# Hybrid-layer kernel: attention steps reordered, output halves crossed in `inter`/`intra`, attention pool cut to one buffer by default, and the first feed-forward norm moved into the attention tail

A Trainium2 kernel in Tile, reviewed for correctness before it was run.

## The reference

~~~python
import numpy as np
import jax
import jax.numpy as jnp
def _softmax(x, axis=-1):
    return jax.nn.softmax(x, axis=axis)
def _gelu(x):
    return jax.nn.gelu(x, approximate=True)
def _silu(x):
    return jax.nn.silu(x)
def _sigmoid(x):
    return jax.nn.sigmoid(x)
def _layernorm(x, axis=-1, eps=1e-05):
    m = jnp.mean(x, axis=axis, keepdims=True)
    v = jnp.var(x, axis=axis, keepdims=True)
    return (x - m) / jnp.sqrt(v + eps)
def _scatter_add(tgt, idx, src, axis=0):
    return tgt.at[idx].add(src)
def _segment_sum(src, seg, n):
    return jax.ops.segment_sum(src, seg, n)
kernel_name = 'mk_hybrid_d1_jaxref_r4_f2905c'
def setup_inputs(seed: int=0):
    np.random.seed(seed)
    _w = jnp.asarray
    def _L0_attn_a_setup():
        import jax, jax.numpy as jnp
        import numpy as np
        DIM = 256
        EPS = 1e-12
        def _rmsnorm(x, gamma):
            norm = jnp.sqrt(jnp.sum(x * x, axis=-1, keepdims=True))
            scale = jnp.asarray(np.sqrt(x.shape[-1]), x.dtype)
            return x / jnp.maximum(norm, EPS) * scale * gamma
        key = jax.random.key(seed)
        k1, k2, k3 = jax.random.split(key, 3)
        b, n, d = (2, 1024, DIM)
        x = jax.random.normal(k1, (b, n, d), dtype=jnp.float32)
        w_qkva = jax.random.normal(k2, (3 * d, d), dtype=jnp.float32) * (1.0 / np.sqrt(d))
        gamma = jnp.ones((d,), dtype=jnp.float32)
        return {'x': x, 'gamma': gamma, 'w_qkva': w_qkva}
    _L0_attn_a_in = _L0_attn_a_setup()
    def _L0_attn_b_setup():
        import jax, jax.numpy as jnp
        import numpy as np
        B, T, D = (2, 512, 256)
        H, DK, DV = (16, 64, 64)
        def _hla(x, W_q, W_k, W_v, W_o):
            b, t, _ = x.shape
            q = (x @ W_q).reshape(b, t, H, DK).transpose(1, 0, 2, 3)
            k = (x @ W_k).reshape(b, t, H, DK).transpose(1, 0, 2, 3)
            v = (x @ W_v).reshape(b, t, H, DV).transpose(1, 0, 2, 3)
            S_K0 = jnp.zeros((b, H, DK, DK), x.dtype)
            C_QV0 = jnp.zeros((b, H, DK, DV), x.dtype)
            G0 = jnp.zeros((b, H, DK, DV), x.dtype)
            def step(carry, qkv):
                S_K, C_QV, G = carry
                q_t, k_t, v_t = qkv
                k_C = jnp.einsum('bhk,bhkv->bhv', k_t, C_QV)
                G = G + k_t[..., :, None] * k_C[..., None, :]
                S_K = S_K + k_t[..., :, None] * k_t[..., None, :]
                C_QV = C_QV + q_t[..., :, None] * v_t[..., None, :]
                S_C = jnp.einsum('bhkj,bhjv->bhkv', S_K, C_QV)
                o_t = jnp.einsum('bhk,bhkv->bhv', q_t, S_C - G)
                return ((S_K, C_QV, G), o_t)
            _, outs = jax.lax.scan(step, (S_K0, C_QV0, G0), (q, k, v))
            out = outs.transpose(1, 0, 2, 3).reshape(b, t, H * DV)
            return out @ W_o
        key = jax.random.key(seed)
        ks = jax.random.split(key, 5)
        scale = 0.1 * (6.0 / (D + D)) ** 0.5
        return {'x': jax.random.normal(ks[0], (B, T, D), dtype=jnp.float32), 'W_q': jax.random.normal(ks[1], (D, H * DK), dtype=jnp.float32) * scale, 'W_k': jax.random.normal(ks[2], (D, H * DK), dtype=jnp.float32) * scale, 'W_v': jax.random.normal(ks[3], (D, H * DV), dtype=jnp.float32) * scale, 'W_o': jax.random.normal(ks[4], (H * DV, D), dtype=jnp.float32) * scale}
    _L0_attn_b_in = _L0_attn_b_setup()
    def _L0_ffn_setup():
        import jax, jax.numpy as jnp
        import numpy as np
        EMB = 256
        FF = 4 * EMB
        def _ternary(w):
            scale = jnp.maximum(jnp.mean(jnp.abs(w)), 1e-08)
            w_t = jnp.clip(jnp.round(w / scale), -1.0, 1.0)
            return w + jax.lax.stop_gradient(w_t - w)
        key = jax.random.key(seed)
        kx, k1, k2, kb1, kb2 = jax.random.split(key, 5)
        x = jax.random.normal(kx, (4, 512, EMB), dtype=jnp.float32)
        lim1 = 1.0 / np.sqrt(EMB)
        lim2 = 1.0 / np.sqrt(FF)
        W1 = jax.random.uniform(k1, (FF, EMB), jnp.float32, -lim1, lim1)
        b1 = jax.random.uniform(kb1, (FF,), jnp.float32, -lim1, lim1)
        W2 = jax.random.uniform(k2, (EMB, FF), jnp.float32, -lim2, lim2)
        b2 = jax.random.uniform(kb2, (EMB,), jnp.float32, -lim2, lim2)
        return {'x': x, 'W1': W1, 'b1': b1, 'W2': W2, 'b2': b2}
    _L0_ffn_in = _L0_ffn_setup()
    _d = {'L0_attn_a_x': _L0_attn_a_in['x'], 'L0_attn_a_gamma': _L0_attn_a_in['gamma'], 'L0_attn_a_w_qkva': _L0_attn_a_in['w_qkva'], 'L0_attn_b_W_q': _L0_attn_b_in['W_q'], 'L0_attn_b_W_k': _L0_attn_b_in['W_k'], 'L0_attn_b_W_v': _L0_attn_b_in['W_v'], 'L0_attn_b_W_o': _L0_attn_b_in['W_o'], 'L0_ffn_W1': _L0_ffn_in['W1'], 'L0_ffn_b1': _L0_ffn_in['b1'], 'L0_ffn_W2': _L0_ffn_in['W2'], 'L0_ffn_b2': _L0_ffn_in['b2']}
    _x0 = _d['L0_attn_a_x']
    _d['L0_attn_a_x'] = jax.random.normal(jax.random.fold_in(jax.random.key(seed), 1), (2, 2048, 256), dtype=_x0.dtype)
    del _x0
    return _d
def reference(L0_attn_a_x, L0_attn_a_gamma, L0_attn_a_w_qkva, L0_attn_b_W_q, L0_attn_b_W_k, L0_attn_b_W_v, L0_attn_b_W_o, L0_ffn_W1, L0_ffn_b1, L0_ffn_W2, L0_ffn_b2):
    def _L0_attn_a_ref(x, gamma, w_qkva):
        import jax, jax.numpy as jnp
        import numpy as np
        DIM = 256
        EPS = 1e-12
        def _rmsnorm(x, gamma):
            norm = jnp.sqrt(jnp.sum(x * x, axis=-1, keepdims=True))
            scale = jnp.asarray(np.sqrt(x.shape[-1]), x.dtype)
            return x / jnp.maximum(norm, EPS) * scale * gamma
        d = x.shape[-1]
        xn = _rmsnorm(x, gamma)
        qkva = jnp.einsum('bnd,ed->bne', xn, w_qkva)
        q, kv, a = (qkva[..., :d], qkva[..., d:2 * d], qkva[..., 2 * d:])
        a = jax.nn.sigmoid(a)
        def binary_operator(e_i, e_j):
            a_i, kv_i = e_i
            a_j, kv_j = e_j
            return (a_j * a_i, a_j * kv_i + kv_j)
        _, kv_scan = jax.lax.associative_scan(binary_operator, (a, kv), axis=1)
        return q * kv_scan
    def _L0_attn_b_ref(x, W_q, W_k, W_v, W_o):
        import jax, jax.numpy as jnp
        import numpy as np
        B, T, D = (2, 512, 256)
        H, DK, DV = (16, 64, 64)
        def _hla(x, W_q, W_k, W_v, W_o):
            b, t, _ = x.shape
            q = (x @ W_q).reshape(b, t, H, DK).transpose(1, 0, 2, 3)
            k = (x @ W_k).reshape(b, t, H, DK).transpose(1, 0, 2, 3)
            v = (x @ W_v).reshape(b, t, H, DV).transpose(1, 0, 2, 3)
            S_K0 = jnp.zeros((b, H, DK, DK), x.dtype)
            C_QV0 = jnp.zeros((b, H, DK, DV), x.dtype)
            G0 = jnp.zeros((b, H, DK, DV), x.dtype)
            def step(carry, qkv):
                S_K, C_QV, G = carry
                q_t, k_t, v_t = qkv
                k_C = jnp.einsum('bhk,bhkv->bhv', k_t, C_QV)
                G = G + k_t[..., :, None] * k_C[..., None, :]
                S_K = S_K + k_t[..., :, None] * k_t[..., None, :]
                C_QV = C_QV + q_t[..., :, None] * v_t[..., None, :]
                S_C = jnp.einsum('bhkj,bhjv->bhkv', S_K, C_QV)
                o_t = jnp.einsum('bhk,bhkv->bhv', q_t, S_C - G)
                return ((S_K, C_QV, G), o_t)
            _, outs = jax.lax.scan(step, (S_K0, C_QV0, G0), (q, k, v))
            out = outs.transpose(1, 0, 2, 3).reshape(b, t, H * DV)
            return out @ W_o
        return _hla(x, W_q, W_k, W_v, W_o)
    def _L0_ffn_ref(x, W1, b1, W2, b2):
        import jax, jax.numpy as jnp
        import numpy as np
        EMB = 256
        FF = 4 * EMB
        def _ternary(w):
            scale = jnp.maximum(jnp.mean(jnp.abs(w)), 1e-08)
            w_t = jnp.clip(jnp.round(w / scale), -1.0, 1.0)
            return w + jax.lax.stop_gradient(w_t - w)
        h = jnp.einsum('bsd,fd->bsf', x, _ternary(W1)) + b1
        h = jax.nn.gelu(h, approximate=False)
        out = jnp.einsum('bsf,df->bsd', h, _ternary(W2)) + b2
        return out
    x = L0_attn_a_x
    x = x + _L0_attn_a_ref(_layernorm(x, axis=-1), L0_attn_a_gamma, L0_attn_a_w_qkva)
    x = x + _L0_ffn_ref(_layernorm(x, axis=-1), L0_ffn_W1, L0_ffn_b1, L0_ffn_W2, L0_ffn_b2)
    x = x + _L0_attn_b_ref(_layernorm(x, axis=-1), L0_attn_b_W_q, L0_attn_b_W_k, L0_attn_b_W_v, L0_attn_b_W_o)
    x = x + _L0_ffn_ref(_layernorm(x, axis=-1), L0_ffn_W1, L0_ffn_b1, L0_ffn_W2, L0_ffn_b2)
    return x
_drawn_inputs = setup_inputs
def setup_inputs(seed=0):
    import zlib
    import numpy as np
    out = dict(_drawn_inputs(seed))
    spreads = {'L0_attn_a_gamma': (1.0, 0.2)}
    factors = {'L0_ffn_b1': 8.0, 'L0_ffn_b2': 200.0}
    for name, (base, spread) in spreads.items():
        noise = np.random.default_rng([zlib.crc32(name.encode()), seed]).standard_normal(out[name].shape)
        drawn = base * np.exp(spread * noise) if base else spread * noise
        out[name] = jnp.asarray(drawn.astype(out[name].dtype))
    for name, factor in factors.items():
        out[name] = (out[name] * factor).astype(out[name].dtype)
    return out
~~~

## The kernel before

This version passed the check below.

~~~python
from contextlib import ExitStack
import concourse.bass as bass
import concourse.tile as tile
from concourse import mybir
from concourse.masks import make_identity, make_upper_triangular
from concourse._compat import with_exitstack
FP = mybir.dt.float32
AF = mybir.ActivationFunctionType
ALU = mybir.AluOpType
AX = mybir.AxisListType
P = 128
B, T, D = 2, 2048, 256
ND = D // P
FF = 4 * D
NF = FF // P
H, DK = 16, 64
NPR = H * DK // P
NCH = B * T // P
CPB = T // P
BC = 4
BT = BC * P
NBLK = T // BT
CH = 64
HC = 2
HT = HC * P
LN_EPS = 1e-5
RMS_EPS = 1e-12
@with_exitstack
def tile_hybrid_kernel(
    ctx: ExitStack,
    tc: tile.TileContext,
    x: bass.AP,
    gamma: bass.AP,
    wqkva_t: bass.AP,
    w_q: bass.AP,
    w_k: bass.AP,
    w_v: bass.AP,
    w_o: bass.AP,
    w1_t: bass.AP,
    b1: bass.AP,
    w2_t: bass.AP,
    b2: bass.AP,
    out: bass.AP,
):
    nc = tc.nc
    xf = x.rearrange("b t d -> (b t) d")
    of = out.rearrange("b t d -> (b t) d")
    const = ctx.enter_context(tc.tile_pool(name="const", bufs=1))
    psum = ctx.enter_context(tc.tile_pool(name="psum", bufs=8, space=bass.MemoryType.PSUM))
    def bank(shape, name):
        return psum.tile(shape, FP, tag="ps", name=name)
    x_sb = const.tile([P, NCH, D], FP, name="x_sb")
    wqkva = const.tile([P, ND, 3 * D], FP, name="wqkva")
    gam = const.tile([P, ND], FP, name="gam")
    b1_sb = const.tile([P, NF], FP, name="b1_sb")
    b2_sb = const.tile([P, D], FP, name="b2_sb")
    w1 = const.tile([P, ND, FF], FP, name="w1")
    w2 = const.tile([P, NF, D], FP, name="w2")
    wq = const.tile([P, ND, H * DK], FP, name="wq")
    wk = const.tile([P, ND, H * DK], FP, name="wk")
    wv = const.tile([P, ND, H * DK], FP, name="wv")
    wo = const.tile([P, NPR, D], FP, name="wo")
    blocks = [b * CPB + k * BC for k in range(NBLK) for b in range(B)]
    def rows(ap, g0, n):
        return ap[g0 * P : (g0 + n) * P, :].rearrange("(c p) d -> p c d", p=P)
    for g0 in blocks:
        nc.sync.dma_start(out=x_sb[:, g0 : g0 + BC, :], in_=rows(xf, g0, BC))
    nc.gpsimd.dma_start(out=wqkva, in_=wqkva_t.rearrange("(c p) e -> p c e", p=P))
    nc.gpsimd.dma_start(out=gam, in_=gamma)
    nc.gpsimd.dma_start(out=w1, in_=w1_t.rearrange("(c p) e -> p c e", p=P))
    nc.gpsimd.dma_start(out=w2, in_=w2_t.rearrange("(c p) e -> p c e", p=P))
    nc.gpsimd.dma_start(out=b1_sb, in_=b1)
    nc.gpsimd.dma_start(out=b2_sb, in_=b2.partition_broadcast(P))
    for w_sb, w_in in ((wq, w_q), (wk, w_k), (wv, w_v), (wo, w_o)):
        nc.gpsimd.dma_start(out=w_sb, in_=w_in.rearrange("(c p) e -> p c e", p=P))
    ident = const.tile([P, P], FP, name="ident")
    make_identity(nc, ident)
    mask = const.tile([P, P], FP, name="mask")
    make_upper_triangular(nc, mask, val=1.0, diag=False)
    nc.gpsimd.affine_select(
        out=mask, in_=mask, compare_op=ALU.not_equal, fill=1.0, base=0,
        pattern=[[-1, P]], channel_multiplier=1,
    )
    mask2 = const.tile([P, CH], FP, name="mask2")
    for c in range(2):
        r = slice(c * CH, (c + 1) * CH)
        nc.gpsimd.tensor_copy(mask2[r, :], mask[r, r])
    ones = const.tile([P, P], FP, name="ones")
    nc.vector.memset(ones, 1.0)
    mhalf = const.tile([P, BC], FP, name="mhalf")
    nc.gpsimd.memset(mhalf, -0.5)
    def normed(pool, g0, n, rms=False):
        st = pool.tile([P, n, 6], FP, tag="st", name=f"st{g0}")
        mv = pool.tile([P, n, 2], FP, tag="mv", name=f"mv{g0}")
        rs = pool.tile([P, n], FP, tag="rs", name=f"rs{g0}")
        for c in range(n):
            nc.vector.bn_stats(st[:, c, :], x_sb[:, g0 + c, :])
            nc.vector.bn_aggr(mv[:, c, :], st[:, c, :])
        var = mv[:, :, 1]
        nc.gpsimd.tensor_scalar_add(rs, var, LN_EPS)
        nc.gpsimd.tensor_tensor(rs, rs, mhalf[:, :n], ALU.pow)
        if rms:
            ss = pool.tile([P, n], FP, tag="ss", name=f"ss{g0}")
            nc.gpsimd.tensor_tensor(ss, var, rs, ALU.mult)
            nc.gpsimd.tensor_tensor(ss, ss, rs, ALU.mult)
            nc.gpsimd.tensor_scalar(ss, ss, float(D), RMS_EPS * RMS_EPS, ALU.mult, ALU.max)
            nc.gpsimd.tensor_tensor(ss, ss, mhalf[:, :n], ALU.pow)
            nc.gpsimd.tensor_scalar_mul(ss, ss, float(D) ** 0.5)
            nc.gpsimd.tensor_tensor(rs, rs, ss, ALU.mult)
        xn = pool.tile([P, n, D], FP, tag="xn", name=f"xn{g0}")
        for c in range(n):
            nc.vector.tensor_scalar(
                xn[:, c, :], x_sb[:, g0 + c, :], mv[:, c, 0:1], rs[:, c : c + 1],
                ALU.subtract, ALU.mult,
            )
        xnT = pool.tile([P, ND, n * P], FP, tag="xnT", name=f"xnT{g0}")
        for d in range(ND):
            pt = bank([P, n * P], f"pt{g0}_{d}")
            for c in range(n):
                nc.tensor.transpose(
                    pt[:, c * P : (c + 1) * P], xn[:, c, d * P : (d + 1) * P], ident
                )
            if rms:
                nc.scalar.activation(xnT[:, d, :], pt, AF.Copy, scale=gam[:, d : d + 1])
            else:
                nc.scalar.copy(xnT[:, d, :], pt)
        return xnT
    def ternary(pool, w, name):
        wf = w.rearrange("p c e -> p (c e)")
        n = wf.shape[1]
        part = pool.tile([P, n // 64], FP, tag="part", name=f"part_{name}")
        nc.vector.tensor_reduce(
            part, wf.rearrange("p (a e) -> p a e", e=64), AX.X, ALU.add, apply_absolute_value=True
        )
        tot = pool.tile([P, 1], FP, tag="tot", name=f"tot_{name}")
        nc.vector.tensor_reduce(tot, part, AX.X, ALU.add)
        pm = bank([P, 1], f"pm_{name}")
        nc.tensor.matmul(pm, lhsT=ones, rhs=tot, start=True, stop=True)
        hs = pool.tile([P, 1], FP, tag="hs", name=f"hs_{name}")
        nc.vector.tensor_scalar(hs, pm, 1.0 / (P * n), 1e-8, ALU.mult, ALU.max)
        nc.vector.tensor_scalar_mul(hs, hs, 0.5)
        nhs = pool.tile([P, 1], FP, tag="nhs", name=f"nhs_{name}")
        nc.vector.tensor_scalar_mul(nhs, hs, -1.0)
        t = pool.tile([P, n], FP, tag="t", name=f"t_{name}")
        nc.vector.tensor_scalar(t, wf, hs, None, ALU.is_gt)
        nc.vector.scalar_tensor_tensor(t, wf, nhs, t, ALU.is_lt, ALU.subtract)
        nc.vector.tensor_tensor(t, wf, t, ALU.add)
        nc.vector.tensor_tensor(wf, wf, t, ALU.subtract)
    def scan_block(pool, g0, last):
        xnT = normed(pool, g0, BC, rms=True)
        for e in range(ND):
            ps = []
            for part in (2, 1, 0):
                pq = bank([P, BT], f"pq{g0}_{e}_{part}")
                col = part * D + e * P
                for d in range(ND):
                    nc.tensor.matmul(
                        pq, lhsT=wqkva[:, d, col : col + P], rhs=xnT[:, d, :],
                        start=(d == 0), stop=(d == ND - 1),
                    )
                ps.append(pq)
            pa, pkv, pq = ps
            a = pool.tile([P, BT], FP, tag="a", name=f"a{g0}_{e}")
            nc.scalar.activation(a, pa, AF.Sigmoid)
            sc = pool.tile([P, BT], FP, tag="sc", bufs=6, name=f"sc{g0}_{e}")
            before = last.get(e)
            nc.vector.tensor_tensor_scan(
                sc, a, pkv, 0.0 if before is None else before[:, BT - 1 : BT], ALU.mult, ALU.add
            )
            last[e] = sc
            y = pool.tile([P, BT], FP, tag="y", name=f"y{g0}_{e}")
            nc.vector.tensor_tensor(y, sc, pq, ALU.mult)
            py = bank([P, BC, P], f"py{g0}_{e}")
            for c in range(BC):
                nc.tensor.transpose(py[:, c, :], y[:, c * P : (c + 1) * P], ident)
            xs = x_sb[:, g0 : g0 + BC, e * P : (e + 1) * P]
            nc.vector.tensor_tensor(xs, xs, py, ALU.add)
    def ffn_block(pool, g0, store):
        xnT = normed(pool, g0, BC)
        hT = pool.tile([P, NF, BT], FP, tag="hT", name=f"hT{g0}")
        for f in range(NF):
            ph = bank([P, BT], f"ph{g0}_{f}")
            for d in range(ND):
                nc.tensor.matmul(
                    ph, lhsT=w1[:, d, f * P : (f + 1) * P], rhs=xnT[:, d, :],
                    start=(d == 0), stop=(d == ND - 1),
                )
            nc.scalar.activation(hT[:, f, :], ph, AF.Gelu, bias=b1_sb[:, f : f + 1])
        for c in range(0, BC, 2):
            po = bank([P, 2, D], f"po{g0}_{c}")
            for j in range(2):
                for f in range(NF):
                    nc.tensor.matmul(
                        po[:, j, :], lhsT=hT[:, f, (c + j) * P : (c + j + 1) * P], rhs=w2[:, f, :],
                        start=(f == 0), stop=(f == NF - 1),
                    )
            ob = pool.tile([P, 2, D], FP, tag="ob", name=f"ob{g0}_{c}")
            nc.vector.tensor_tensor(
                ob, po, b2_sb.unsqueeze(1).to_broadcast([P, 2, D]), ALU.add
            )
            xs = x_sb[:, g0 + c : g0 + c + 2, :]
            nc.gpsimd.tensor_tensor(xs, xs, ob, ALU.add)
        if store:
            nc.sync.dma_start(out=rows(of, g0, BC), in_=x_sb[:, g0 : g0 + BC, :])
    def attention(pool, state):
        halves = [slice(0, CH), slice(CH, P)]
        def feats(h, p):
            return slice(p * P + h * DK, p * P + (h + 1) * DK)
        steps = [(b, n) for n in range(CPB) for b in range(B)]
        d = [dict() for _ in steps]
        before = {}
        cur = {}
        def norm(s):
            b, n = steps[s]
            if n % HC == 0:
                cur[b] = normed(pool, b * CPB + n, HC)
            d[s]["xnT"] = cur[b]
            d[s]["o"] = (n % HC) * P
        def project_q(s):
            b, n = steps[s]
            if n % HC == 0:
                xnT = d[s]["xnT"]
                qT = pool.tile([P, NPR, HT], FP, tag="qT", bufs=2, name=f"qT{b}_{n}")
                for p0 in range(0, NPR, 2):
                    pq = bank([P, 2, HT], f"hq{b}_{n}_{p0}")
                    for j in range(2):
                        for e in range(ND):
                            nc.tensor.matmul(
                                pq[:, j, :], lhsT=wq[:, e, (p0 + j) * P : (p0 + j + 1) * P],
                                rhs=xnT[:, e, :], start=(e == 0), stop=(e == ND - 1),
                            )
                    nc.scalar.copy(qT[:, p0 : p0 + 2, :], pq)
                cur[b, "q"] = qT
            o = d[s]["o"]
            d[s]["qT"] = cur[b, "q"][:, :, o : o + P]
        def project(s, w, nm):
            b, n = steps[s]
            o = d[s]["o"]
            t = pool.tile([P, H * DK], FP, tag=nm, name=f"{nm}{b}_{n}")
            for h in range(2):
                pk = bank([P, 512], f"h{nm}{b}_{n}_{h}")
                for e in range(ND):
                    nc.tensor.matmul(
                        pk, lhsT=d[s]["xnT"][:, e, o : o + P], rhs=w[:, e, h * 512 : (h + 1) * 512],
                        start=(e == 0), stop=(e == ND - 1),
                    )
                nc.scalar.copy(t[:, h * 512 : (h + 1) * 512], pk)
            d[s][nm] = t
        def turned(src, s, nm):
            b, n = steps[s]
            t = pool.tile([P, NPR, P], FP, tag=nm, name=f"{nm}{b}_{n}")
            for g in range(2):
                pt = bank([P, 4, P], f"h{nm}{b}_{n}_{g}")
                for j in range(4):
                    nc.tensor.transpose(pt[:, j, :], src(4 * g + j), ident)
                nc.vector.tensor_copy(t[:, 4 * g : 4 * g + 4, :], pt)
            d[s][nm] = t
        mask8 = mask2.unsqueeze(1).to_broadcast([P, NPR, CH])
        def products(s, left, nm):
            b, n = steps[s]
            banks = [bank([P, NPR, CH], f"h{nm}{b}_{n}_{h}") for h in range(2)]
            for p in range(NPR):
                for c in range(2):
                    for h in range(2):
                        nc.tensor.matmul(
                            banks[h][halves[c], p, :], lhsT=d[s][left][halves[h], p, halves[c]],
                            rhs=d[s]["qT"][halves[h], p, halves[c]], start=True, stop=True,
                        )
            d[s][nm] = []
            for h in range(2):
                pm = pool.tile([P, NPR, CH], FP, tag=f"{nm}{h}", name=f"{nm}{b}_{n}_{h}")
                nc.vector.tensor_tensor(pm, banks[h], mask8, ALU.mult)
                d[s][nm].append(pm)
        def inter(s, sums, nm):
            b, n = steps[s]
            banks = [bank([P, NPR, CH], f"h{nm}{b}_{n}_{c}") for c in range(2)]
            for c in range(2):
                if d[s][sums][c] is None:
                    continue
                for p in range(NPR):
                    for h in range(2):
                        nc.tensor.matmul(
                            banks[c][halves[h], p, :], lhsT=d[s][sums][c][halves[h], p, :],
                            rhs=d[s]["qT"][halves[h], p, halves[c]],
                            start=(p == 0), stop=False, skip_group_check=True,
                        )
            d[s][nm + "b"] = banks
        def intra(s, sums, nat, pm, nm):
            b, n = steps[s]
            banks = d[s][nm + "b"]
            for p in range(NPR):
                for c in range(2):
                    for h in range(2):
                        nc.tensor.matmul(
                            banks[c][halves[h], p, :], lhsT=d[s][nat][halves[c], feats(h, p)],
                            rhs=d[s][pm][h][halves[c], p, :],
                            start=(d[s][sums][c] is None and p == 0), stop=True,
                            skip_group_check=True,
                        )
            t = pool.tile([P, NPR, P], FP, tag=nm, name=f"{nm}{b}_{n}")
            for c in range(2):
                nc.scalar.copy(t[:, :, halves[c]], banks[c])
            d[s][nm] = t
        def update(s, left, right, sums):
            b, n = steps[s]
            prev = before.get((b, sums))
            last = n == CPB - 1
            banks = [bank([P, NPR, DK], f"h{sums}{b}_{n}_{c}") for c in range(1 if last else 2)]
            for p in range(NPR):
                for c in range(len(banks)):
                    for h in range(2):
                        nc.tensor.matmul(
                            banks[c][halves[h], p, :], lhsT=d[s][left][halves[c], feats(h, p)],
                            rhs=d[s][right][halves[c], feats(h, p)], start=True, stop=True,
                        )
            d[s][sums] = [prev]
            for c in range(len(banks)):
                t = state.tile([P, NPR, DK], FP, tag=f"{sums}{b}", bufs=3, name=f"{sums}{b}_{n}_{c}")
                if prev is None:
                    nc.vector.tensor_copy(t, banks[c])
                else:
                    nc.vector.tensor_tensor(t, prev, banks[c], ALU.add)
                d[s][sums].append(t)
                prev = t
            before[b, sums] = prev
        def outward(s):
            b, n = steps[s]
            py = bank([P, D], f"hy{b}_{n}")
            for p in range(NPR):
                nc.tensor.matmul(
                    py, lhsT=d[s]["oT"][:, p, :], rhs=wo[:, p, :],
                    start=(p == 0), stop=(p == NPR - 1),
                )
            xs = x_sb[:, b * CPB + n, :]
            nc.vector.tensor_tensor(xs, xs, py, ALU.add)
        def keys(s):
            kN = d[s]["kN"]
            turned(lambda p: kN[:, p * P : (p + 1) * P], s, "kT")
        norm(0)
        norm(1)
        project(0, wk, "kN")
        project_q(0)
        project(0, wv, "vN")
        keys(0)
        update(0, "kN", "kN", "S")
        for s in range(len(steps) + 1):
            here, past, ahead = s < len(steps), s > 0, s + 1 < len(steps)
            if past:
                uN = d[s - 1]["uN"].rearrange("p a e -> p (a e)")
                d[s - 1]["uN"] = uN
                update(s - 1, "uN", "vN", "M")
            if here:
                inter(s, "S", "uT")
                products(s, "kT", "p1")
            if past:
                inter(s - 1, "M", "oT")
                products(s - 1, "uT", "p2")
            if s + 2 < len(steps):
                norm(s + 2)
            if ahead:
                project(s + 1, wk, "kN")
                project_q(s + 1)
            if here:
                intra(s, "S", "kN", "p1", "uT")
            if past:
                intra(s - 1, "M", "vN", "p2", "oT")
            if ahead:
                update(s + 1, "kN", "kN", "S")
            if ahead:
                project(s + 1, wv, "vN")
                keys(s + 1)
            if here:
                uT = d[s]["uT"]
                turned(lambda p: uT[:, p, :], s, "uN")
            if past:
                outward(s - 1)
                d[s - 1].clear()
    with tc.tile_pool(name="scan", bufs=2) as scan_pool, tc.tile_pool(name="ffn1", bufs=2) as ffn_pool:
        last = [{} for _ in range(B)]
        with tc.tile_pool(name="tern", bufs=2) as tern_pool:
            for i, g0 in enumerate(blocks):
                scan_block(scan_pool, g0, last[g0 // CPB])
                if i == 0:
                    ternary(tern_pool, w1, "w1")
                if i == 1:
                    ternary(tern_pool, w2, "w2")
        for g0 in blocks:
            ffn_block(ffn_pool, g0, store=False)
    with tc.tile_pool(name="attn", bufs=2) as attn_pool, tc.tile_pool(name="state", bufs=1) as state_pool:
        with tc.manual_schedule(engines={mybir.EngineType.PE}):
            attention(attn_pool, state_pool)
    with tc.tile_pool(name="ffn2", bufs=2) as ffn_pool:
        for g0 in blocks:
            ffn_block(ffn_pool, g0, store=True)
def kernel(**inputs):
    import numpy as _np
    import concourse.bacc as _bacc
    import concourse.tile as _tile
    from concourse import mybir as _mybir
    from concourse.bass_utils import run_bass_kernel_spmd as _run
    def given(name):
        return _np.asarray(inputs[name])
    laid_out = {
        "x": given("L0_attn_a_x"),
        "gamma": given("L0_attn_a_gamma").reshape(ND, P).T,
        "wqkva_t": given("L0_attn_a_w_qkva").T,
        "w_q": given("L0_attn_b_W_q"),
        "w_k": given("L0_attn_b_W_k"),
        "w_v": given("L0_attn_b_W_v"),
        "w_o": given("L0_attn_b_W_o"),
        "w1_t": given("L0_ffn_W1").T,
        "b1": given("L0_ffn_b1").reshape(NF, P).T,
        "w2_t": given("L0_ffn_W2").T,
        "b2": given("L0_ffn_b2"),
    }
    nc = _bacc.Bacc("TRN2", target_bir_lowering=False, num_devices=1)
    arrays, args = {}, []
    for name, a in laid_out.items():
        a = _np.ascontiguousarray(a)
        arrays[f"in_{name}_dram"] = a
        args.append(nc.dram_tensor(f"in_{name}_dram", a.shape, _mybir.dt.from_np(a.dtype), kind="ExternalInput").ap())
    out = nc.dram_tensor("out_0_dram", (B, T, D), _mybir.dt.float32, kind="ExternalOutput").ap()
    with _tile.TileContext(nc) as tc:
        tile_hybrid_kernel(tc, *args, out)
    r = _run(nc, [arrays], core_ids=[0])
    return r.results[0]["out_0_dram"]
~~~

## The change

The change reorders the tensor-engine program of the attention phase so that projections, transposes and state updates of neighbouring steps fill each other's waits. For chunk half `c = 1` it sends each head's result to the opposite partition half, so that consecutive small matmuls use different parts of the array, and it undoes the swap when PSUM is copied out. Queries are now projected per step. The attention pool drops to one buffer, with two kept for `qT`, `kN` and `vN`, and the space saved lets the first block's norm of the last feed-forward run at the end of attention through `then()`.

~~~diff
--- before.py
+++ after.py
@@ -21,9 +21,8 @@
 BT = BC * P
 NBLK = T // BT
 CH = 64
 HC = 2
-HT = HC * P
 LN_EPS = 1e-5
 RMS_EPS = 1e-12
 @with_exitstack
 def tile_hybrid_kernel(
@@ -174,10 +173,11 @@
             for c in range(BC):
                 nc.tensor.transpose(py[:, c, :], y[:, c * P : (c + 1) * P], ident)
             xs = x_sb[:, g0 : g0 + BC, e * P : (e + 1) * P]
             nc.vector.tensor_tensor(xs, xs, py, ALU.add)
-    def ffn_block(pool, g0, store):
-        xnT = normed(pool, g0, BC)
+    def ffn_block(pool, g0, store, xnT=None):
+        if xnT is None:
+            xnT = normed(pool, g0, BC)
         hT = pool.tile([P, NF, BT], FP, tag="hT", name=f"hT{g0}")
         for f in range(NF):
             ph = bank([P, BT], f"ph{g0}_{f}")
             for d in range(ND):
@@ -201,9 +201,9 @@
             xs = x_sb[:, g0 + c : g0 + c + 2, :]
             nc.gpsimd.tensor_tensor(xs, xs, ob, ALU.add)
         if store:
             nc.sync.dma_start(out=rows(of, g0, BC), in_=x_sb[:, g0 : g0 + BC, :])
-    def attention(pool, state):
+    def attention(pool, state, then):
         halves = [slice(0, CH), slice(CH, P)]
         def feats(h, p):
             return slice(p * P + h * DK, p * P + (h + 1) * DK)
         steps = [(b, n) for n in range(CPB) for b in range(B)]
@@ -213,36 +213,31 @@
         def norm(s):
             b, n = steps[s]
             if n % HC == 0:
                 cur[b] = normed(pool, b * CPB + n, HC)
-            d[s]["xnT"] = cur[b]
-            d[s]["o"] = (n % HC) * P
+            o = (n % HC) * P
+            d[s]["xnT"] = cur[b][:, :, o : o + P]
         def project_q(s):
             b, n = steps[s]
-            if n % HC == 0:
-                xnT = d[s]["xnT"]
-                qT = pool.tile([P, NPR, HT], FP, tag="qT", bufs=2, name=f"qT{b}_{n}")
-                for p0 in range(0, NPR, 2):
-                    pq = bank([P, 2, HT], f"hq{b}_{n}_{p0}")
-                    for j in range(2):
-                        for e in range(ND):
-                            nc.tensor.matmul(
-                                pq[:, j, :], lhsT=wq[:, e, (p0 + j) * P : (p0 + j + 1) * P],
-                                rhs=xnT[:, e, :], start=(e == 0), stop=(e == ND - 1),
-                            )
-                    nc.scalar.copy(qT[:, p0 : p0 + 2, :], pq)
-                cur[b, "q"] = qT
-            o = d[s]["o"]
-            d[s]["qT"] = cur[b, "q"][:, :, o : o + P]
+            t = pool.tile([P, NPR, P], FP, tag="qT", bufs=2, name=f"qT{b}_{n}")
+            for g in range(2):
+                pq = bank([P, 4, P], f"hq{b}_{n}_{g}")
+                for j in range(4):
+                    for e in range(ND):
+                        nc.tensor.matmul(
+                            pq[:, j, :], lhsT=wq[:, e, (4 * g + j) * P : (4 * g + j + 1) * P],
+                            rhs=d[s]["xnT"][:, e, :], start=(e == 0), stop=(e == ND - 1),
+                        )
+                nc.scalar.copy(t[:, 4 * g : 4 * g + 4, :], pq)
+            d[s]["qT"] = t
         def project(s, w, nm):
             b, n = steps[s]
-            o = d[s]["o"]
-            t = pool.tile([P, H * DK], FP, tag=nm, name=f"{nm}{b}_{n}")
+            t = pool.tile([P, H * DK], FP, tag=nm, bufs=2, name=f"{nm}{b}_{n}")
             for h in range(2):
                 pk = bank([P, 512], f"h{nm}{b}_{n}_{h}")
                 for e in range(ND):
                     nc.tensor.matmul(
-                        pk, lhsT=d[s]["xnT"][:, e, o : o + P], rhs=w[:, e, h * 512 : (h + 1) * 512],
+                        pk, lhsT=d[s]["xnT"][:, e, :], rhs=w[:, e, h * 512 : (h + 1) * 512],
                         start=(e == 0), stop=(e == ND - 1),
                     )
                 nc.scalar.copy(t[:, h * 512 : (h + 1) * 512], pk)
             d[s][nm] = t
@@ -273,15 +268,15 @@
                 d[s][nm].append(pm)
         def inter(s, sums, nm):
             b, n = steps[s]
             banks = [bank([P, NPR, CH], f"h{nm}{b}_{n}_{c}") for c in range(2)]
-            for c in range(2):
-                if d[s][sums][c] is None:
-                    continue
-                for p in range(NPR):
+            for p in range(NPR):
+                for c in range(2):
+                    if d[s][sums][c] is None:
+                        continue
                     for h in range(2):
                         nc.tensor.matmul(
-                            banks[c][halves[h], p, :], lhsT=d[s][sums][c][halves[h], p, :],
+                            banks[c][halves[h ^ c], p, :], lhsT=d[s][sums][c][halves[h], p, :],
                             rhs=d[s]["qT"][halves[h], p, halves[c]],
                             start=(p == 0), stop=False, skip_group_check=True,
                         )
             d[s][nm + "b"] = banks
@@ -291,16 +286,17 @@
             for p in range(NPR):
                 for c in range(2):
                     for h in range(2):
                         nc.tensor.matmul(
-                            banks[c][halves[h], p, :], lhsT=d[s][nat][halves[c], feats(h, p)],
+                            banks[c][halves[h ^ c], p, :], lhsT=d[s][nat][halves[c], feats(h, p)],
                             rhs=d[s][pm][h][halves[c], p, :],
                             start=(d[s][sums][c] is None and p == 0), stop=True,
                             skip_group_check=True,
                         )
             t = pool.tile([P, NPR, P], FP, tag=nm, name=f"{nm}{b}_{n}")
-            for c in range(2):
-                nc.scalar.copy(t[:, :, halves[c]], banks[c])
+            nc.scalar.copy(t[:, :, halves[0]], banks[0])
+            for h in range(2):
+                nc.scalar.copy(t[halves[h], :, halves[1]], banks[1][halves[h ^ 1], :, :])
             d[s][nm] = t
         def update(s, left, right, sums):
             b, n = steps[s]
             prev = before.get((b, sums))
@@ -339,40 +335,43 @@
         norm(0)
         norm(1)
         project(0, wk, "kN")
         project_q(0)
+        keys(0)
         project(0, wv, "vN")
-        keys(0)
         update(0, "kN", "kN", "S")
         for s in range(len(steps) + 1):
             here, past, ahead = s < len(steps), s > 0, s + 1 < len(steps)
-            if past:
-                uN = d[s - 1]["uN"].rearrange("p a e -> p (a e)")
-                d[s - 1]["uN"] = uN
-                update(s - 1, "uN", "vN", "M")
             if here:
                 inter(s, "S", "uT")
                 products(s, "kT", "p1")
-            if past:
-                inter(s - 1, "M", "oT")
-                products(s - 1, "uT", "p2")
-            if s + 2 < len(steps):
-                norm(s + 2)
             if ahead:
                 project(s + 1, wk, "kN")
-                project_q(s + 1)
             if here:
                 intra(s, "S", "kN", "p1", "uT")
             if past:
                 intra(s - 1, "M", "vN", "p2", "oT")
             if ahead:
-                update(s + 1, "kN", "kN", "S")
-            if ahead:
                 project(s + 1, wv, "vN")
-                keys(s + 1)
             if here:
                 uT = d[s]["uT"]
                 turned(lambda p: uT[:, p, :], s, "uN")
+                d[s]["uN"] = d[s]["uN"].rearrange("p a e -> p (a e)")
+            if ahead:
+                update(s + 1, "kN", "kN", "S")
+            if here:
+                update(s, "uN", "vN", "M")
+            if s + 2 < len(steps):
+                norm(s + 2)
+            if s + 1 == len(steps):
+                then()
+            if ahead:
+                project_q(s + 1)
+            if here:
+                inter(s, "M", "oT")
+                products(s, "uT", "p2")
+            if ahead:
+                keys(s + 1)
             if past:
                 outward(s - 1)
                 d[s - 1].clear()
     with tc.tile_pool(name="scan", bufs=2) as scan_pool, tc.tile_pool(name="ffn1", bufs=2) as ffn_pool:
@@ -385,14 +384,18 @@
                 if i == 1:
                     ternary(tern_pool, w2, "w2")
         for g0 in blocks:
             ffn_block(ffn_pool, g0, store=False)
-    with tc.tile_pool(name="attn", bufs=2) as attn_pool, tc.tile_pool(name="state", bufs=1) as state_pool:
-        with tc.manual_schedule(engines={mybir.EngineType.PE}):
-            attention(attn_pool, state_pool)
-    with tc.tile_pool(name="ffn2", bufs=2) as ffn_pool:
-        for g0 in blocks:
-            ffn_block(ffn_pool, g0, store=True)
+    with tc.tile_pool(name="norm2", bufs=1) as norm_pool:
+        ready = []
+        def then():
+            ready.append(normed(norm_pool, blocks[0], BC))
+        with tc.tile_pool(name="attn", bufs=1) as attn_pool, tc.tile_pool(name="state", bufs=1) as state_pool:
+            with tc.manual_schedule(engines={mybir.EngineType.PE}):
+                attention(attn_pool, state_pool, then)
+        with tc.tile_pool(name="ffn2", bufs=2) as ffn_pool:
+            for i, g0 in enumerate(blocks):
+                ffn_block(ffn_pool, g0, store=True, xnT=ready[0] if i == 0 else None)
 def kernel(**inputs):
     import numpy as _np
     import concourse.bacc as _bacc
     import concourse.tile as _tile
~~~

## The check

The check is the build for the chip, then a run in the instruction-level simulator with its race detector on. The run must end, and the outputs must be finite and agree with the reference within bounds. The ways it can end:

A. it passes
B. a data race: two accesses to the same memory (SBUF, PSUM or DRAM) that nothing orders
C. a semaphore race: a wait that different increments can meet, or an increment or clear that is not ordered with a wait and can change what the wait sees
D. deadlock or hang: instructions wait on each other for ever, whether the build finds the cycle, the simulator stops, or the run times out
E. NaN or inf turns up in an output or on the way
F. wrong values: finite, but they differ from the reference by more than the check allows
G. a read of memory that was never written or still holds another tile's data, or an access out of bounds
H. the build refuses the kernel: no space, an operand or instruction that the hardware rules do not allow, or a check of the builder such as low-precision accumulation
I. the chip stops the program with an error

## The review, before the run

**Single-slot tags in the attention pool (highest risk).** The pool is now `tc.tile_pool(name="attn", bufs=1)`. Only `qT`, `kN` and `vN` pass `bufs=2`, so every other tag must have at most one live tile.

`xnT` does not. `steps = [(b, n) for n in range(CPB) for b in range(B)]` gives s=0:(0,0), s=1:(1,0), s=2:(0,1), s=3:(1,1). With `HC = 2`, `norm` calls `normed` only when `n % HC == 0`, that is at s=0, 1, 4, 5 and so on.
- The tile from `norm(0)` sits in `cur[0]` and is read by steps 0 and 2.
- The tile from `norm(1)` sits in `cur[1]` and is read by steps 1 and 3.
- `d[s]["xnT"] = cur[b][:, :, o : o + P]` is a view, not a copy.

Two `xnT` tiles must therefore live together. `normed` allocates with `tag="xnT"` and no `bufs`, so it inherits 1.

The resulting cycle is:
1. `norm(1)`'s `nc.scalar.copy(xnT[:, d, :], pt)` is the first write of the second tile, so it needs the slot of the first.
2. That slot frees after the last readers of `cur[0]`: `project(2, wk, "kN")`, `project(2, wv, "vN")` and `project_q(2)`, all in trip s=1.
3. The tensor engine is under `manual_schedule`, so those matmuls follow `project(1, wk, "kN")` of trip s=0.
4. `project(1, wk, "kN")` reads the second `xnT`, which is still waiting at step 1.

Nothing breaks this. `kN2` also may not be first-written before `kN1`, so freeing the engine order would not help. The old pool had `bufs=2`, exactly enough. The build should find this slot deadlock.

**Other single-slot tags, checked safe.**
- `xn`, `st`, `mv`, `rs`: consumed inside one `normed` call.
- `kT`: `keys(s+1)` follows `products(s, "kT", "p1")` in the trip.
- `p1`: written by `products`, read by `intra` in the same trip.
- `p2`: `intra(s-1, "M", …)` precedes `products(s, "uT", "p2")`.
- `uT`: last read by `products(s, "uT", "p2")`, before `intra(s+1)`.
- `uN`: last read by `update(s, "uN", "vN", "M")`.
- `oT`: read by `outward(s-1)` at the end of the trip.

**Two-slot tags.** `vN(s-1)` is last read by `intra(s-1, "M", "vN", …)`, ahead of `project(s+1, wv, "vN")`. `kN` and `qT` also need two. All fit.

**State.** Three slots per `S`/`M` and batch hold `prev`, `t0` and `t1`. Each batch's next update comes two steps later, after `inter` has read the old tiles.

**PSUM.** There are eight banks. Two `oT` banks are held across the trip boundary and two `uT` banks open beside them, leaving four for products, projections and transposes, which drain promptly.

**Accumulation flags.** `start=(p == 0)` is issued once per bank and partition half, and later `p` use disjoint columns. This fits the Trainium skill's page on PSUM: a first matmul clears the bits of the bank in the quadrants it writes, and later columns then overwrite. Reordering `p` outside `c` does not disturb this, because the banks or quadrants differ.

**Half swap.** `inter` and `intra` both write `banks[c][halves[h ^ c], …]`. The copy reads `banks[1][halves[h ^ 1]]` into `t[halves[h], :, halves[1]]`, which undoes it. Operand halves start at partition 0 or 64, and `intra` already used differing row and column halves.

**`then()`.** It runs at s=31. Rows 0 to 3 of `x_sb` received their last `outward` long before. Its `xnT` lives in `norm_pool`, which encloses `ffn2`.

**Space.** Constants take about 89 KiB, attention about 52, state 24 and `norm2` about 8. That is below the roughly 208 KiB usable.

**Numerics.** The mathematics is unchanged.

Least trusted place: `xnT` in `normed` when called with `attn_pool`.

Chances: A 4%, B 1%, C 0%, D 91%, E 0%, F 1%, G 1%, H 2%, I 0%.
Forecast: D.

## The result

The version deadlocked.

~~~text
DeadlockException: Deadlock detected!
Tile xnT16_1670 (needed by I-1674, InstTensorCopy from kernel.py::125) is waiting for a slot of tag 'xnT' of pool 'attn' (bufs=1); all of that tag's slots are held by xnT0_1649.
Tile xn18_3041 (needed by I-3042, InstTensorScalarPtr from kernel.py::111) is waiting for a slot of tag 'xn' of pool 'attn' (bufs=1); all of that tag's slots are held by xn2_2653.
Tile mv4_4155 (needed by I-4158, InstBNStatsAggregate from kernel.py::97) is waiting for a slot of tag 'mv' of pool 'attn' (bufs=1); all of that tag's slots are held by mv18_3033.
Tile st20_4542 (needed by I-4545, InstBNStats from kernel.py::96) is waiting for a slot of tag 'st' of pool 'attn' (bufs=1); all of that tag's slots are held by st4_4154.
If the tiles on a line above must be live at the same time, raise bufs= for their tag or give some of them another tag.
  line 426, in kernel: with _tile.TileContext(nc) as tc:
~~~

## The repair

A later version passed the same check. Against the failing version:

~~~diff
--- before.py
+++ after.py
@@ -1,4 +1,4 @@
-from contextlib import ExitStack
+from contextlib import ExitStack, contextmanager
 import concourse.bass as bass
 import concourse.tile as tile
 from concourse import mybir
@@ -45,9 +45,16 @@
     xf = x.rearrange("b t d -> (b t) d")
     of = out.rearrange("b t d -> (b t) d")
     const = ctx.enter_context(tc.tile_pool(name="const", bufs=1))
-    psum = ctx.enter_context(tc.tile_pool(name="psum", bufs=8, space=bass.MemoryType.PSUM))
-    def bank(shape, name):
-        return psum.tile(shape, FP, tag="ps", name=name)
+    banks_of = {}
+    def bank(shape, name, tag="ps"):
+        pool, bufs = banks_of[tag]
+        return pool.tile(shape, FP, tag=tag, bufs=bufs, name=name)
+    @contextmanager
+    def psum(name, **tags):
+        with tc.tile_pool(name=name, bufs=1, space=bass.MemoryType.PSUM) as pool:
+            banks_of.clear()
+            banks_of.update({tag: (pool, n) for tag, n in tags.items()})
+            yield
     x_sb = const.tile([P, NCH, D], FP, name="x_sb")
     wqkva = const.tile([P, ND, 3 * D], FP, name="wqkva")
     gam = const.tile([P, ND], FP, name="gam")
@@ -218,7 +225,7 @@
             d[s]["xnT"] = cur[b][:, :, o : o + P]
         def project_q(s):
             b, n = steps[s]
-            t = pool.tile([P, NPR, P], FP, tag="qT", bufs=2, name=f"qT{b}_{n}")
+            t = pool.tile([P, NPR, P], FP, tag="qT", name=f"qT{b}_{n}")
             for g in range(2):
                 pq = bank([P, 4, P], f"hq{b}_{n}_{g}")
                 for j in range(4):
@@ -231,7 +238,7 @@
             d[s]["qT"] = t
         def project(s, w, nm):
             b, n = steps[s]
-            t = pool.tile([P, H * DK], FP, tag=nm, bufs=2, name=f"{nm}{b}_{n}")
+            t = pool.tile([P, H * DK], FP, tag=nm, name=f"{nm}{b}_{n}")
             for h in range(2):
                 pk = bank([P, 512], f"h{nm}{b}_{n}_{h}")
                 for e in range(ND):
@@ -243,7 +250,7 @@
             d[s][nm] = t
         def turned(src, s, nm):
             b, n = steps[s]
-            t = pool.tile([P, NPR, P], FP, tag=nm, name=f"{nm}{b}_{n}")
+            t = pool.tile([P, NPR, P], FP, tag=nm, bufs=1, name=f"{nm}{b}_{n}")
             for g in range(2):
                 pt = bank([P, 4, P], f"h{nm}{b}_{n}_{g}")
                 for j in range(4):
@@ -263,12 +270,12 @@
                         )
             d[s][nm] = []
             for h in range(2):
-                pm = pool.tile([P, NPR, CH], FP, tag=f"{nm}{h}", name=f"{nm}{b}_{n}_{h}")
+                pm = pool.tile([P, NPR, CH], FP, tag=f"{nm}{h}", bufs=1, name=f"{nm}{b}_{n}_{h}")
                 nc.vector.tensor_tensor(pm, banks[h], mask8, ALU.mult)
                 d[s][nm].append(pm)
         def inter(s, sums, nm):
             b, n = steps[s]
-            banks = [bank([P, NPR, CH], f"h{nm}{b}_{n}_{c}") for c in range(2)]
+            banks = [bank([P, NPR, CH], f"h{nm}{b}_{n}_{c}", nm) for c in range(2)]
             for p in range(NPR):
                 for c in range(2):
                     if d[s][sums][c] is None:
@@ -292,7 +299,7 @@
                             start=(d[s][sums][c] is None and p == 0), stop=True,
                             skip_group_check=True,
                         )
-            t = pool.tile([P, NPR, P], FP, tag=nm, name=f"{nm}{b}_{n}")
+            t = pool.tile([P, NPR, P], FP, tag=nm, bufs=1, name=f"{nm}{b}_{n}")
             nc.scalar.copy(t[:, :, halves[0]], banks[0])
             for h in range(2):
                 nc.scalar.copy(t[halves[h], :, halves[1]], banks[1][halves[h ^ 1], :, :])
@@ -374,7 +381,11 @@
             if past:
                 outward(s - 1)
                 d[s - 1].clear()
-    with tc.tile_pool(name="scan", bufs=2) as scan_pool, tc.tile_pool(name="ffn1", bufs=2) as ffn_pool:
+    with (
+        psum("psum1", ps=8),
+        tc.tile_pool(name="scan", bufs=2) as scan_pool,
+        tc.tile_pool(name="ffn1", bufs=2) as ffn_pool,
+    ):
         last = [{} for _ in range(B)]
         with tc.tile_pool(name="tern", bufs=2) as tern_pool:
             for i, g0 in enumerate(blocks):
@@ -389,10 +400,14 @@
         ready = []
         def then():
             ready.append(normed(norm_pool, blocks[0], BC))
-        with tc.tile_pool(name="attn", bufs=1) as attn_pool, tc.tile_pool(name="state", bufs=1) as state_pool:
-            with tc.manual_schedule(engines={mybir.EngineType.PE}):
-                attention(attn_pool, state_pool, then)
-        with tc.tile_pool(name="ffn2", bufs=2) as ffn_pool:
+        with (
+            psum("psum2", ps=4, uT=2, oT=2),
+            tc.tile_pool(name="attn", bufs=2) as attn_pool,
+            tc.tile_pool(name="state", bufs=1) as state_pool,
+            tc.manual_schedule(engines={mybir.EngineType.PE}),
+        ):
+            attention(attn_pool, state_pool, then)
+        with psum("psum3", ps=8), tc.tile_pool(name="ffn2", bufs=2) as ffn_pool:
             for i, g0 in enumerate(blocks):
                 ffn_block(ffn_pool, g0, store=True, xnT=ready[0] if i == 0 else None)
 def kernel(**inputs):
~~~

## Which parts matter

Each of these was run through the same check:

- only the part of the repair at lines 1 to 1 (from `from contextlib import ExitStack`) of the failing version: deadlocked, as before
- only the part of the repair at lines 234 to 246 (from `t = pool.tile([P, H * DK], FP, tag=nm, bufs=2, name=f"{nm}{b}_{n}")`) of the failing version: deadlocked, as before
- only the part of the repair at lines 266 to 266 (from `pm = pool.tile([P, NPR, CH], FP, tag=f"{nm}{h}", name=f"{nm}{b}_{n}_{h`) of the failing version: deadlocked, as before
- the repair without its part at lines 234 to 246 (from `t = pool.tile([P, H * DK], FP, tag=nm, bufs=2, name=f"{nm}{b}_{n}")`) of the failing version: passed the check
- the repair without its part at lines 266 to 266 (from `pm = pool.tile([P, NPR, CH], FP, tag=f"{nm}{h}", name=f"{nm}{b}_{n}_{h`) of the failing version: passed the check
- the repair without its part at lines 271 to 295 (from `banks = [bank([P, NPR, CH], f"h{nm}{b}_{n}_{c}") for c in range(2)]`) of the failing version: deadlocked ("DeadlockException: Deadlock detected! / Tile xn4_4167 (needed by I-4168, InstTensorScalarPtr from kernel.py::118) is waiting for a slot of tag 'xn' of pool 'attn' (bufs=2); all of that tag's slots are held by xn18_3045, xn2_2657. / Tile mv6_5669 (needed by I-5672, InstBNStatsAggregate from kernel.py::104) is waiting for a slot of tag 'mv' of pool 'attn' (bufs=2); all of that tag's slots are held by mv20_4547, mv4_4159.")

## Why

**The fault.** `tc.tile_pool(name="attn", bufs=1)` gives every tag without its own `bufs` one slot. `normed` allocates `xnT = pool.tile([P, ND, n * P], FP, tag="xnT", name=f"xnT{g0}")`, so `xnT` has one slot. The attention loop needs two.

`steps` alternates the batches: steps 0 and 2 are batch 0 with n = 0 and 1, and steps 1 and 3 are batch 1. `norm` calls `normed` only when `n % HC == 0`, with `HC = 2`. The tile `xnT0`, made by `norm(0)`, serves steps 0 and 2. The tile `xnT16`, made by `norm(1)` with g0 = 1·16 + 0, serves steps 1 and 3. The change also made `d[s]["xnT"]` a slice of that tile, but a slice holds the tile just as the offset `o` did before.

The cycle runs as follows.
1. The ScalarE copy `nc.scalar.copy(xnT[:, d, :], pt)` is the first write of `xnT16` and needs the slot of `xnT0`.
2. That slot frees only after step 2's `project(2, wk, "kN")`, `project(2, wv, "vN")` and `project_q(2)`, all in trip s = 1.
3. TensorE is under `manual_schedule`, and its order puts `project(1, wk, "kN")` of trip s = 0 before them.
4. That projection reads `xnT16`.

This is the first line of the tool's message: `xnT16_1670` waits and `xnT0_1649` holds the slot. The other three lines follow from it. Vector work ran ahead, but the transposes that read `xn2` are behind the stuck projection. So `xn2` keeps its slot, `xn18` waits, `mv18` stays held, `mv4` waits, and `st20` waits behind `st4`.

**The repair.** The line `tc.tile_pool(name="attn", bufs=2) as attn_pool` restores two `xnT` slots, as in the version before. That is a cure and not a silencing. The next tile, `xnT2`, is made by `norm(4)` in trip s = 2, after the last reader of `xnT0` in trip s = 1. The tile `xnT18`, made in trip s = 3, follows the readers of `xnT16` in trip s = 2 in the same way. No run isolates this line, but the tool names that tag and its one slot. Setting `bufs=2` on the `xnT` tag alone would be smaller; not run.

**Lines without a part in it.** The import does nothing alone; the repair's `psum` context manager uses it. The part at lines 234 to 246, which touches the tiles of `project` and `turned`, and the line 266 for `p1` and `p2`, each leave the deadlock when applied alone. The repair also passes when either one of the two is left out. Dropping `bufs=2` from `qT` is neutral once the pool default is 2.

**The PSUM split.** The repair also divides the banks in attention into `ps=4, uT=2, oT=2`. The repair without its part at lines 271 to 295 deadlocks, now at `xn4`, with `xn18` and `xn2` holding both slots. That part includes the tag passed by `inter`. Without it the `uT` and `oT` accumulators fall back to tag `ps`, which has only four banks, while the other four stand unused.

Counted by hand, trip s = 2 then holds one `oT` bank of step 1, whose `c = 0` sum is `None`. It holds two `uT` banks as well, and `products` needs two more from the one left. TensorE stops before the transposes of `xn2`, which fits that message.

This shows that the split deadlocks when that part, with its tag, is left out. It does not show whether the failing version's eight shared banks would also have deadlocked once `attn` had two buffers. No run shows that.

## On a chip

The build stops with the exception, so no program reaches a chip, and no run shows one there. By the code, the wait is a true cycle and not only a checker's objection: a program that kept these waits could never pass them, and the Trainium skill's page on debugging hangs lists an unsatisfiable set of dependencies among the causes of a hang.

## The review in hindsight

The forecast and the named tile were right. The deciding step was to take the new pool default, list every tag without its own `bufs`, and ask how many tiles of each are live. Writing out `steps` gave "Two `xnT` tiles must therefore live together", and following TensorE's order closed the cycle.

One supporting sentence is weak: "`kN2` also may not be first-written before `kN1`, so freeing the engine order would not help." A `kN` tile is first written by the ScalarE copy of its first half, after that half's matmuls have already read `xnT`. The order of `kN` therefore does not directly delay those reads. The tiles that the matmuls write are banks of the shared `ps` tag, and the first-write order of that tag is the one that would matter.

The PSUM paragraph, "leaving four for products, projections and transposes, which drain promptly", is a judgment and not a count by trip. The runs do not test eight shared banks with two `xnT` slots, so it stays open.

## What to carry to other kernels

When a pool's default `bufs` is lowered, list every tag allocated from it, including those made inside helpers called with that pool, and count the live tiles of each. A tile kept in a dictionary and sliced by later steps stays live until the last slice is read, and interleaving two batches can double the count. On an engine with a fixed program order, check that the readers that free a slot do not come after an instruction that needs the tile waiting for it. When shared PSUM banks are split by tag, move the allocations to the new tags in the same change, because the smaller shared group may not hold them.
